# A change to a kernel

A Trainium2 kernel in Tile for eight cores. Each change is traced through the code before it is run; then its result is given, and at the end why.

## The inputs

From the reference program:

~~~python
kernel_name = 'mk_adj_resnorm_d2_adj_r2_3a7ebd'
_drawn_inputs = setup_float32
def setup_float32(seed: int=0):
    np.random.seed(seed)
    _w = jnp.asarray
    def _rec_inputs():
        import jax
        import jax.numpy as jnp
        _gk = jax.random.key(0)
        x = 7.22e-05 + 1 * jax.random.normal(jax.random.fold_in(_gk, 1), (16, 512, 128), jnp.float32)
        _a = jax.random.bernoulli(jax.random.fold_in(_gk, 2), 0.03125, (512, 512))
        _a = jnp.logical_or(_a, jnp.swapaxes(_a, -1, -2))
        _a = jnp.logical_or(_a, jnp.eye(512, dtype=bool))
        _af = _a.astype(jnp.float32)
        _af = _af * jax.random.uniform(jax.random.fold_in(_gk, 3), (512, 512), jnp.float32, 0.05, 0.000976562)
        adj = _af
        return (x, adj)
    x, adj = _rec_inputs()
    def _L0_gnn_setup():
        import jax, jax.numpy as jnp
        import numpy as np
        N_STEPS = 8
        SPATIAL_SCALE = 1.0
        key = jax.random.key(0)
        ks = jax.random.split(key, 6)
        B, N, D = (32, 512, 128)
        x = jax.random.normal(ks[0], (B, N, D), dtype=jnp.float32)
        adj_mx = jax.random.uniform(ks[1], (N, N), dtype=jnp.float32) / N
        alpha_train = jnp.ones((N,), dtype=jnp.float32)
        w = jnp.eye(D, dtype=jnp.float32) + 0.01 * jax.random.normal(ks[2], (D, D), dtype=jnp.float32)
        d = jax.random.uniform(ks[3], (D,), dtype=jnp.float32)
        fc_in_w = jax.random.normal(ks[4], (D, D), dtype=jnp.float32) * (1.0 / np.sqrt(D))
        fc_in_b = jnp.zeros((D,), dtype=jnp.float32)
        return {'x': x, 'adj_mx': adj_mx, 'alpha_train': alpha_train, 'w': w, 'd': d, 'fc_in_w': fc_in_w, 'fc_in_b': fc_in_b, 'vt': 0}
    _L0_gnn_all = _L0_gnn_setup()
    _L0_gnn_in = {k: v for k, v in _L0_gnn_all.items() if k in ('alpha_train', 'w', 'd', 'fc_in_w', 'fc_in_b')}
    del _L0_gnn_all
    def _L1_gnn_setup():
        import jax, jax.numpy as jnp
        import numpy as np
        B, N, IN_DIM, OUT_DIM, H = (2, 2048, 128, 128, 4)
        HEAD_DIM = OUT_DIM // H
        EDGE_P = 0.01
        key = jax.random.key(0)
        k1, k2, k3 = jax.random.split(key, 3)
        h = jax.random.normal(k1, (B, N, IN_DIM), dtype=jnp.float32)
        W = jax.random.normal(k2, (IN_DIM, 3 * OUT_DIM), dtype=jnp.float32) / np.sqrt(IN_DIM)
        adj = (jax.random.uniform(k3, (N, N)) < EDGE_P).astype(jnp.float32)
        adj = jnp.maximum(adj, jnp.eye(N, dtype=jnp.float32))
        return {'h': h, 'W': W, 'adj': adj}
    _L1_gnn_all = _L1_gnn_setup()
    _L1_gnn_in = {k: v for k, v in _L1_gnn_all.items() if k in ('W',)}
    del _L1_gnn_all
    return {'x': x, 'adj': adj, 'L0_gnn_alpha_train': _L0_gnn_in['alpha_train'], 'L0_gnn_w': _L0_gnn_in['w'], 'L0_gnn_d': _L0_gnn_in['d'], 'L0_gnn_fc_in_w': _L0_gnn_in['fc_in_w'], 'L0_gnn_fc_in_b': _L0_gnn_in['fc_in_b'], 'L1_gnn_W': _L1_gnn_in['W']}
def setup_float32(seed=0):
    import zlib
    import numpy as np
    out = dict(_drawn_inputs(seed))
    spreads = {'L0_gnn_alpha_train': (1.0, 0.2), 'L0_gnn_fc_in_b': (0.0, 0.1)}
    factors = {}
    for name, (base, spread) in spreads.items():
        noise = np.random.default_rng([zlib.crc32(name.encode()), seed]).standard_normal(out[name].shape)
        drawn = base * np.exp(spread * noise) if base else spread * noise
        out[name] = jnp.asarray(drawn.astype(out[name].dtype))
    for name, factor in factors.items():
        out[name] = (out[name] * factor).astype(out[name].dtype)
    return out
def setup_inputs():
    return {k: jnp.asarray(v).astype(jnp.bfloat16) for k, v in setup_float32(0).items()}
~~~

## The kernel

This version passes the check below.

~~~python
from math import comb
import concourse.bass as bass
from concourse import mybir
from concourse.masks import make_identity
AF = mybir.ActivationFunctionType
ALU = mybir.AluOpType
ET = mybir.EngineType
BF = mybir.dt.bfloat16
F32 = mybir.dt.float32
U16 = mybir.dt.uint16
STEPS = 8
DT = 1.0 / STEPS
GROUP = [list(range(8))]
def input_shard_spec():
    return {"x": (("core_a", "core_b", "hbm"), None, None)}
PIECES = ((0, (0, 1)), (0, (2, 3)), (1, (0, 1)), (1, (2,)), (1, (3,)))
WARM = 8
BIAS = {}
class Buf:
    def __init__(self, kind, early=0):
        self.kind, self.early, self.users, self.slot, self.tile = kind, early, [], None, None
class Op:
    def __init__(self, eng, dur, fn, deps, order, bufs, lag):
        self.eng, self.dur, self.fn, self.lag = eng, dur, fn, lag
        self.deps = [d for d in deps if d is not None]
        self.order = [d for d in order if d is not None]
        self.bufs = bufs
        self.tag = self.neg = None
        for b in bufs:
            if b.users and b.users[0] not in self.deps:
                self.order.append(b.users[0])
            b.users.append(self)
        self.start = self.end = None
        self.prio = 0.0
class Plan:
    LOOK = 0.6
    SAME = {"A": 140, "V": 60, "G": 60}
    HOP = {"P": 200, "A": 150, "V": 150, "G": 150, "D": 600}
    def __init__(self):
        self.ops, self.tag = [], "init"
    def __call__(self, eng, dur, fn, deps=(), order=(), bufs=(), lag=0):
        o = Op(eng, dur if isinstance(dur, dict) else {eng: dur}, fn, deps, order, list(bufs), lag)
        o.tag = self.tag
        self.ops.append(o)
        return o
    def ready(self, d, eng):
        if d.chosen == eng:
            return d.end + d.lag + self.SAME.get(eng, 0)
        return d.end + d.lag + self.HOP.get(d.chosen, 0)
    def rank(self, bias=None):
        succ = {}
        for o in self.ops:
            for d in o.deps:
                succ.setdefault(id(d), []).append((o, 170 + d.lag))
            for d in o.order:
                succ.setdefault(id(d), []).append((o, 0))
        for o in reversed(self.ops):
            o.path = min(o.dur.values()) + max([n.path + h for n, h in succ.get(id(o), [])], default=0.0)
            o.prio = o.path + (bias or {}).get(o.tag, 0.0)
        return succ
    def schedule(self, slots, bias=None):
        succ = self.rank(bias)
        wait = {}
        cand = {e: [] for e in "PAVGDS"}
        def enter(o):
            for e in o.dur:
                r = max([self.ready(d, e) for d in o.deps] + [d.start for d in o.order], default=0.0)
                cand[e].append((-o.prio, o.seq, r, o))
                cand[e].sort(key=lambda c: c[:2])
        for i, o in enumerate(self.ops):
            o.seq, o.start, o.end = i, None, None
            for b in o.bufs:
                b.slot = b.tile = None
                b.left = len(b.users)
                b.until = 0.0
        for o in self.ops:
            wait[id(o)] = sum(d.end is None for d in o.deps) + sum(d.start is None for d in o.order)
            if not wait[id(o)]:
                enter(o)
        done, t = [], 0.0
        free = {"P": 1650.0, "A": 1400.0, "V": 300.0, "G": 3500.0, "D": 0.0, "S": 4000.0}
        avail = {k: 0.0 for k in slots if k[0] == "M" or len(k) == 3}
        def pick(b):
            if b.slot is not None:
                return b.slot
            if b.kind == "S":
                names = ["S0", "S1", "S2"]
            else:
                names = (["M0", "M1"], ["M0", "M1", "S2a", "S2b"], ["M0", "M1", "S2a", "S2b", "S1a", "S1b", "S0a", "S0b"])[b.early]
            for k in names:
                if all(avail[q] is not None and avail[q] <= t for q in ([k + "a", k + "b"] if b.kind == "S" else [k])):
                    return k
            return None
        def parts(b):
            return [b.slot + "a", b.slot + "b"] if b.kind == "S" else [b.slot]
        while len(done) < len(self.ops):
            issued = False
            for e in "PAVGDS":
                if free[e] > t:
                    continue
                hold = None
                for c in cand[e]:
                    o, r = c[3], c[2]
                    if r > t:
                        if len(o.dur) == 1 and (hold is None or r < hold):
                            hold = r
                        continue
                    if hold is not None and hold < t + self.LOOK * o.dur[e]:
                        continue
                    if len(o.dur) > 1 and any(x != e and free[x] <= t and o.dur[x] < o.dur[e] for x in o.dur):
                        continue
                    got = [pick(b) for b in o.bufs]
                    if any(g is None for g in got):
                        continue
                    for b, g in zip(o.bufs, got):
                        b.slot = g
                        for q in parts(b):
                            avail[q] = None
                    o.start, o.chosen = t, e
                    o.end = free[e] = t + o.dur[e] * (1.6 if e == "P" and t < 5000 else 1.0)
                    done.append(o)
                    for x in o.dur:
                        cand[x] = [k for k in cand[x] if k[3] is not o]
                    for n, _ in succ.get(id(o), []):
                        wait[id(n)] -= 1
                        if not wait[id(n)]:
                            enter(n)
                    for b in o.bufs:
                        b.left -= 1
                        b.until = max(b.until, o.end)
                        if not b.left:
                            for q in parts(b):
                                avail[q] = b.until + 100
                    issued = True
                    break
            if not issued:
                nxt = [f for f in free.values() if f > t] + [v for v in avail.values() if v is not None and v > t]
                nxt += [c[2] for l in cand.values() for c in l if c[2] > t]
                assert nxt, "no schedule"
                t = min(nxt)
        return done
def pe(n, cols):
    return n * max(27, cols * 0.513 + 2)
def vp(n):
    return 65 + 1.04 * n
def vs(n):
    return 65 + 0.52 * n
def ap(n):
    return 51 + n / 1.2
def kernel(tc, ins, outs):
    nc = tc.nc
    x, adj = ins["x"], ins["adj"]
    alpha, w, d = ins["L0_gnn_alpha_train"], ins["L0_gnn_w"], ins["L0_gnn_d"]
    fcw, fcb, W = ins["L0_gnn_fc_in_w"], ins["L0_gnn_fc_in_b"], ins["L1_gnn_W"]
    out = outs[0]
    with (
        tc.sbuf_pool(name="sb", bufs=1) as sb,
        tc.psum_pool(name="ps", bufs=1) as ps,
        tc.manual_schedule(engines={ET.PE, ET.Activation, ET.DVE, ET.SP, ET.Pool}),
    ):
        def mm(o, lhsT, rhs, start=False, stop=True):
            nc.tensor.matmul(o, lhsT=lhsT, rhs=rhs, start=start, stop=stop, skip_group_check=True)
        al = sb.tile([128, 4], BF, name="al")
        nc.sync.dma_start(out=al[:], in_=alpha.rearrange("(p t) -> p t", t=4))
        wt = sb.tile([128, 128], BF, name="wt")
        nc.sync.dma_start(out=wt[:], in_=w[:, :])
        An = sb.tile([128, 4, 512], BF, name="An")
        adj_v = adj.rearrange("(p t) m -> p t m", p=128)
        for t in range(4):
            nc.sync.dma_start(out=An[:, t, :], in_=adj_v[:, t, :])
        ident = sb.tile([128, 128], BF, name="ident")
        make_identity(nc, ident[:])
        dcol = sb.tile([128, 1], BF, name="dcol")
        nc.gpsimd.dma_start(out=dcol[:], in_=d.rearrange("(p o) -> p o", o=1))
        bcol = sb.tile([128, 1], BF, name="bcol")
        nc.gpsimd.dma_start(out=bcol[:], in_=fcb.rearrange("(p o) -> p o", o=1))
        xs = sb.tile([128, 2, 4, 128], BF, name="xs")
        nc.sync.dma_start(out=xs[:], in_=x.rearrange("b (p t) d -> p b t d", p=128))
        fw = sb.tile([128, 128], BF, name="fw")
        nc.sync.dma_start(out=fw[:], in_=fcw[:, :])
        Wt = sb.tile([128, 384], BF, name="Wt")
        nc.sync.dma_start(out=Wt[:], in_=W[:, :])
        nc.scalar.preload_act_table_set("natural_log_exp_and_others")
        dz = sb.tile([128, 512], BF, name="dz")
        nc.vector.memset(dz[:], 0.0)
        pid = nc.tensor.partition_id()
        eps = sb.tile([128, 1], F32, name="eps")
        nc.vector.memset(eps[:], 1e-5)
        nhalf = sb.tile([128, 4], F32, name="nhalf")
        nc.vector.memset(nhalf[:], -0.5)
        Qs = sb.tile([128, 9, 16], BF, name="Qs")
        Bz = sb.tile([128, 9, 128], BF, name="Bz")
        binom = sb.tile([128, 144], BF, name="binom")
        nc.gpsimd.memset(Bz[:], 0.0)
        nc.gpsimd.memset(Qs[:, 0, :], 0.0)
        for k in range(9):
            nc.gpsimd.memset(binom[:, 16 * k : 16 * k + 16], float(comb(8, k)))
            nc.gpsimd.tensor_scalar(Bz[:, k, k : k + 1], bcol[:], float(comb(8, k)), None, op0=ALU.mult)
        v = sb.tile([128, 2, 4, 4, 33], BF, name="v")
        nc.gpsimd.memset(v[:, :, :, :, 32:33], 1.0)
        offd = sb.tile([128, 128], U16, name="offd")
        nc.gpsimd.tensor_scalar(offd[:], ident[:], 0.0, 65535.0, op0=ALU.is_equal, op1=ALU.mult)
        heads = sb.tile([128, 128], BF, name="heads")
        nc.gpsimd.memset(heads[:], 0.0)
        for h in range(4):
            nc.gpsimd.memset(heads[32 * h : 32 * h + 32, 32 * h : 32 * h + 32], 1.0)
        ones = sb.tile([128, 1], BF, name="ones")
        nc.gpsimd.memset(ones[:], 1.0)
        Uc = sb.tile([128, 4, 128], BF, name="Uc")
        nc.gpsimd.memset(Uc[:], 0.0)
        nc.gpsimd.memset(Uc[:, :, 8:9], 1.0)
        banks = {"M0": 0, "M1": 1}
        for i in range(3):
            banks[f"S{i}"] = banks[f"S{i}a"] = 2 + 2 * i
            banks[f"S{i}b"] = 3 + 2 * i
        def T(b):
            if b.tile is None:
                shape = [128, 2, 512] if b.kind == "S" else [128, 512]
                b.tile = ps.tile(shape, F32, name=f"ps{len(T.made)}", offset=2048 * banks[b.slot])
                T.made.append(b)
            return b.tile[:]
        T.made = []
        wu = ps.tile([128, 512], F32, name="wu", offset=2048)
        def f4(b):
            return T(b).rearrange("p (t c) -> p t c", t=4)
        def bf(b):
            return T(b).bitcast(BF)
        A2s = sb.tile([128, 64, 4], BF, name="A2s")
        A3s = sb.tile([128, 64, 4], BF, name="A3s")
        A2T = sb.tile([128, 512, 4], BF, name="A2T")
        A3T = sb.tile([128, 512, 4], BF, name="A3T")
        every = [sb.tile([128, 8, 256], BF, name=f"every{i}") for i in range(4)]
        PG = sb.tile([128, 8, 160], BF, name="PG")
        Pmine = sb.tile([128, 160], BF, name="Pmine")
        Ptmp = sb.tile([128, 144], F32, name="Ptmp")
        Rs = sb.tile([128, 9, 16], BF, name="Rs")
        ctx = tc.collective(replica_groups=GROUP, shared_outs=[A2T[:], A3T[:], PG[:]] + [ev[:] for ev in every], sems=8)
        cc = ctx.__enter__()
        op = Plan()
        def arrive(t):
            o = op("D", 0, None)
            o.start = o.end = t
            o.chosen = "D"
            op.ops.remove(o)
            return o
        i_al, i_wt, i_d, i_b = arrive(2000), arrive(2600), arrive(3300), arrive(3700)
        i_an = [arrive(3150 + 400 * t) for t in range(4)]
        i_xs, i_fw, i_W = arrive(5200), arrive(5400), arrive(5700)
        def copy(e, o, i):
            if e == "A":
                nc.scalar.copy(o, i)
            else:
                nc.vector.tensor_copy(o, i)
        def evac(n):
            return {"A": ap(n), "V": vp(n)}
        ca = sb.tile([128, 4], F32, name="ca")
        u1 = sb.tile([128, 4], F32, name="u1")
        nca = sb.tile([128, 4], F32, name="nca")
        ujunk = sb.tile([128, 512], BF, name="ujunk")
        o1 = op("A", 100, lambda e: nc.scalar.activation(ca[:], al[:], AF.Exp, scale=-1.0), [i_al])
        def f(e):
            nc.vector.tensor_scalar(ca[:], ca[:], 1.0, 2.0 / DT, op0=ALU.add, op1=ALU.mult)
            nc.vector.reciprocal(ca[:], ca[:])
        o_ca = op("V", 300, f, [o1])
        o_nca = op("V", 60, lambda e: nc.vector.tensor_scalar(nca[:], ca[:], -1.0, None, op0=ALU.mult), [o_ca])
        op.tag = "W"
        prev = None
        for i in range(WARM):
            prev = op("P", 133, lambda e: mm(wu[:, 0:256], dz[:, 0:128], dz[:, 0:256], start=True), order=[prev])
        op.tag = "A"
        AT = sb.tile([128, 4, 512], BF, name="AT")
        AnS = sb.tile([128, 4, 512], BF, name="AnS")
        MK = sb.tile([128, 4, 512], U16, name="MK")
        dgv = sb.tile([128, 4, 128], BF, name="dgv")
        dgm = sb.tile([128, 4, 128], U16, name="dgm")
        o_at, o_ans, o_raw, o_u1 = [], [], [], []
        for t in range(4):
            op.tag = "A"
            def f(e, t=t):
                if e == "A":
                    nc.scalar.activation(AnS[:, t, :], An[:, t, :], AF.Copy, scale=ca[:, t : t + 1])
                else:
                    nc.vector.tensor_scalar(AnS[:, t, :], An[:, t, :], ca[:, t : t + 1], None, op0=ALU.mult)
            o = op("AV", {"A": 575, "V": 263}, f, [i_an[t], o_ca])
            o = op(
                "V",
                190,
                lambda e, t=t: nc.vector.scalar_tensor_tensor(AnS[:, t, t::4], ident[:], nca[:, t : t + 1], AnS[:, t, t::4], op0=ALU.mult, op1=ALU.add),
                [o, o_nca],
            )
            o_ans.append(o)
            o_u1.append(op("A", 700, lambda e, t=t: nc.scalar.activation(ujunk[:], AnS[:, t, :], AF.Copy, accum_out=u1[:, t : t + 1]), [o]))
            b = Buf("M", 2)
            def f(e, t=t, b=b):
                for s in range(4):
                    nc.tensor.transpose(bf(b)[:, s * 128 : (s + 1) * 128], AnS[:, t, s::4], ident[:])
            o = op("P", pe(4, 128), f, [o], bufs=[b])
            o_at.append(
                op("AV", {"A": 478, "V": 331}, lambda e, t=t, b=b: copy(e, AT[:, :, t * 128 : (t + 1) * 128], bf(b)[:, 0:512].rearrange("p (s c) -> p s c", s=4)), [o], bufs=[b])
            )
            op.tag = "raw"
            def f(e, t=t):
                nc.gpsimd.tensor_tensor(dgv[:, t, :], An[:, t, t::4], ident[:], op=ALU.mult)
            o_raw.append(op("G", 350, f, [i_an[t]]))
        o_u1 = op("V", 80, lambda e: nc.vector.tensor_copy(Uc[:, :, 7], u1[:]), o_u1)
        o_mk = op("V", 610, lambda e: nc.vector.tensor_scalar(MK[:], AT[:], 0.0, 65535.0, op0=ALU.not_equal, op1=ALU.mult), o_at)
        o = op("V", 220, lambda e: nc.vector.tensor_scalar(dgm[:], dgv[:], 0.0, 65535.0, op0=ALU.not_equal, op1=ALU.mult), o_raw)
        o_mks = []
        for t in range(4):
            def f(e, t=t):
                blk = MK[:, t, t * 128 : (t + 1) * 128]
                nc.gpsimd.tensor_tensor(blk, blk, offd[:], op=ALU.min)
                nc.gpsimd.tensor_tensor(blk, blk, dgm[:, t, :], op=ALU.max)
            o_mks.append(op("G", 700, f, [o_mk, o]))
        op.tag = "R"
        ImR = sb.tile([128, 128], BF, name="ImR")
        R1 = sb.tile([128, 128], BF, name="R1")
        R2 = sb.tile([128, 128], BF, name="R2")
        dc = sb.tile([128, 1], F32, name="dc")
        wT = sb.tile([128, 128], BF, name="wT")
        wTs = sb.tile([128, 128], BF, name="wTs")
        b1 = Buf("M", 2)
        o = op("P", pe(1, 128), lambda e: nc.tensor.transpose(bf(b1)[:, 0:128], wt[:], ident[:]), [i_wt], bufs=[b1])
        oc = op("V", 75, lambda e: nc.vector.tensor_scalar(dc[:], dcol[:], 0.0, 1.0, op0=ALU.max, op1=ALU.min), [i_d])
        o1 = op("V", 131, lambda e: nc.vector.tensor_copy(wT[:], bf(b1)[:, 0:128]), [o], bufs=[b1])
        o2 = op("V", 200, lambda e: nc.vector.tensor_scalar(wTs[:], bf(b1)[:, 0:128], dc[:, 0:1], DT, op0=ALU.mult, op1=ALU.mult), [o, oc], bufs=[b1])
        b2 = Buf("M", 2)
        o = op("P", pe(1, 128), lambda e: mm(T(b2)[:, 0:128], wTs[:], wT[:], start=True), [o1, o2], bufs=[b2])
        o_R1 = op("V", 200, lambda e: nc.vector.scalar_tensor_tensor(R1[:], ident[:], 1.0 - DT, T(b2)[:, 0:128], op0=ALU.mult, op1=ALU.add), [o], bufs=[b2])
        o_imr = op("V", 200, lambda e: nc.vector.scalar_tensor_tensor(ImR[:], ident[:], DT, T(b2)[:, 0:128], op0=ALU.mult, op1=ALU.subtract), [o], bufs=[b2])
        b2b = Buf("M", 2)
        o = op("P", pe(1, 128), lambda e: mm(T(b2b)[:, 0:128], R1[:], R1[:], start=True), [o_R1], bufs=[b2b])
        o_R2 = op("V", 198, lambda e: nc.vector.tensor_copy(R2[:], T(b2b)[:, 0:128]), [o], bufs=[b2b])
        b = Buf("M", 2)
        o = op("P", 100, lambda e, b=b: mm(T(b)[:, 0:16], ident[:], ident[:, bass.ds(pid * 16, 16)], start=True), [arrive(2900)], bufs=[b])
        o_Rs = {0: op("V", 80, lambda e, b=b: nc.vector.tensor_copy(Rs[:, 0, :], T(b)[:, 0:16]), [o], bufs=[b])}
        for lhs, o_l, src_e, dst_e, n in ((R1, o_R1, 0, 1, 1), (R2, o_R2, 0, 2, 2), (R2, o_R2, 2, 4, 2), (R2, o_R2, 4, 6, 2), (R2, o_R2, 6, 8, 1)):
            b = Buf("M", 2)
            o = op("P", 27, lambda e, b=b, lhs=lhs, src_e=src_e, n=n: mm(T(b)[:, 0 : 16 * n], lhs[:], Rs[:, src_e : src_e + n, :], start=True), [o_l, o_Rs[src_e + n - 1]], bufs=[b])
            o = op("V", 65 + 16 * n, lambda e, b=b, dst_e=dst_e, n=n: nc.vector.tensor_copy(Rs[:, dst_e : dst_e + n, :], T(b)[:, 0 : 16 * n].rearrange("p (n c) -> p n c", n=n)), [o], bufs=[b])
            for i in range(n):
                o_Rs[dst_e + i] = o
        o_Q = {1: op("V", 65, lambda e: nc.vector.tensor_scalar(Qs[:, 1, :], Rs[:, 0, :], DT, None, op0=ALU.mult), [o_Rs[0]])}
        for e_ in range(1, 8):
            b = Buf("M", 2)
            o = op("P", 27, lambda e, b=b, e_=e_: mm(T(b)[:, 0:16], ImR[:], Qs[:, e_, :], start=True), [o_imr, o_Q[e_]], bufs=[b])
            o_Q[e_ + 1] = op(
                "V",
                85,
                lambda e, b=b, e_=e_: nc.vector.scalar_tensor_tensor(Qs[:, e_ + 1, :], Rs[:, e_, :], DT * comb(8, e_), T(b)[:, 0:16], op0=ALU.mult, op1=ALU.add),
                [o, o_Rs[e_]],
                bufs=[b],
            )
        o_QI = op("V", 80, lambda e: nc.vector.tensor_tensor(Qs[:, 8, :], Qs[:, 8, :], Rs[:, 0, :], op=ALU.add), [o_Q[8]])
        b = Buf("M", 2)
        def f(e, b=b):
            mm(T(b)[:, 0:144], fw[:], Rs[:].rearrange("p e c -> p (e c)"), start=True)
            for k in range(9):
                mm(T(b)[:, 144:160], Bz[:, k, :], Rs[:, k, :])
        o = op("P", 400, f, [i_fw, i_b, o_Rs[8]], bufs=[b])
        o1 = op("V", 215, lambda e, b=b: nc.vector.tensor_tensor(Ptmp[:], T(b)[:, 0:144], binom[:], op=ALU.mult), [o], bufs=[b])
        o2 = op("V", 80, lambda e, b=b: nc.vector.tensor_copy(Pmine[:, 144:160], T(b)[:, 144:160]), [o], bufs=[b])
        o3 = op("V", 220, lambda e: nc.vector.tensor_tensor(Pmine[:, 0:144], Ptmp[:], Qs[:].rearrange("p e c -> p (e c)"), op=ALU.add), [o1, o_QI])
        def f(e):
            cc.remote_dma_broadcast_einops(PG[:], Pmine[:], remote_sem=cc.sems[2], repeat="R p f -> S p R f")
            cc.wait_inc(cc.sems[2], 16, acquire=[PG[:]])
        o_PG = op("G", 100, f, [o2, o3], lag=2200)
        def Pk(k):
            return PG[:, :, (8 - k) * 16 : (8 - k) * 16 + 16]
        o_P = {k: o_PG for k in range(9)}
        op.tag = "F"
        GW = sb.tile([128, 2, 128], BF, name="GW")
        GM = sb.tile([128, 128], F32, name="GM")
        GP = sb.tile([128, 128], BF, name="GP")
        tr4 = sb.tile([1, 4], F32, name="tr4")
        ok4 = sb.tile([1, 4], F32, name="ok4")
        okn = sb.tile([1, 1], F32, name="okn")
        flag = sb.tile([1, 1], mybir.dt.int32, name="flag")
        g_w = []
        for i in range(2):
            b = Buf("M", 2)
            o = op("P", pe(1, 128), lambda e, b=b, i=i: mm(T(b)[:, 0:128], Wt[:, 128 * i : 128 * i + 128], Wt[:, 128 * i : 128 * i + 128], start=True), [i_W], bufs=[b])
            g_w.append(op("V", 200, lambda e, b=b, i=i: nc.vector.tensor_tensor(GW[:, i, :], T(b)[:, 0:128], heads[:], op=ALU.mult), [o], bufs=[b]))
        b = Buf("M", 2)
        def f(e, b=b):
            for i in range(2):
                mm(T(b)[:, 128 * i : 128 * i + 128], GW[:, i, :], GW[:, 1 - i, :], start=(i == 0))
        o = op("P", pe(2, 128), f, g_w, bufs=[b])
        o = op("V", 200, lambda e, b=b: nc.vector.tensor_copy(GM[:], T(b)[:, 0:128]), [o], bufs=[b])
        o = op("V", 200, lambda e, b=b: nc.vector.tensor_tensor(GP[:], T(b)[:, 128:256], GM[:], op=ALU.mult), [o], bufs=[b])
        b = Buf("M", 2)
        o = op("P", pe(1, 128), lambda e, b=b: mm(T(b)[0:1, 0:128], ones[:], GP[:], start=True), [o], bufs=[b])
        def f(e, b=b):
            nc.vector.tensor_reduce(tr4[:], T(b)[0:1, 0:128].rearrange("p (h c) -> p h c", h=4), axis=mybir.AxisListType.X, op=ALU.add)
            nc.vector.tensor_scalar(ok4[:], tr4[:], (75.0 * 32.0**0.5 / 128.0) ** 4, None, op0=ALU.is_lt)
            nc.vector.tensor_reduce(okn[:], ok4[:], axis=mybir.AxisListType.X, op=ALU.add)
            nc.vector.tensor_scalar(flag[:], okn[:], 3.5, None, op0=ALU.is_lt)
        o = op("V", 560, f, [o], bufs=[b])
        guard = {}
        def f(e):
            guard["bad"] = nc.values_load(
                flag[0:1, 0:1], engines=(ET.PE, ET.Activation, ET.DVE), min_val=0, max_val=1, skip_runtime_bounds_check_because="flag"
            )
        o_flag = op("V", 100, f, [o], lag=300)
        sm = sb.tile([128, 512], F32, name="sm")
        mb = sb.tile([128, 512], F32, name="mb")
        sE = sb.tile([128, 512], BF, name="sE")
        sET = sb.tile([128, 512], BF, name="sET")
        smx = sb.tile([128, 1], F32, name="smx")
        srs = sb.tile([128, 1], F32, name="srs")
        def safe_softmax(bank, bb, ts):
            for t in ts:
                nc.vector.tensor_scalar(mb[:], An[:, t, :], 0.0, -1e30, op0=ALU.is_equal, op1=ALU.mult)
                for h in range(4):
                    hs = slice(32 * h, 32 * h + 32)
                    mm(bank[:, 0:512], qT[hs, bb, t * 128 : (t + 1) * 128], kT[hs, bb, :].rearrange("p (s q) -> p q s", s=4), start=True)
                    nc.vector.tensor_tensor(sm[:], bank[:, 0:512], mb[:], op=ALU.add)
                    nc.vector.tensor_reduce(smx[:], sm[:], axis=mybir.AxisListType.X, op=ALU.max)
                    nc.vector.tensor_scalar(smx[:], smx[:], -(32.0**-0.5), None, op0=ALU.mult)
                    nc.scalar.activation(sE[:], sm[:], AF.Exp, scale=32.0**-0.5, bias=smx[:, 0:1])
                    tb = bank.bitcast(BF)
                    for s in range(4):
                        nc.tensor.transpose(tb[:, s * 128 : (s + 1) * 128], sE[:, s::4], ident[:])
                    nc.vector.tensor_copy(sET[:], tb[:, 0:512])
                    for s in range(4):
                        mm(bank[:, 0:33], sET[:, s * 128 : (s + 1) * 128], v[:, bb, s, h, :], start=(s == 0))
                    nc.vector.reciprocal(srs[:], bank[:, 32:33])
                    nc.vector.tensor_scalar(r2[:, bb, t, h, :], bank[:, 0:32], srs[:, 0:1], None, op0=ALU.mult)
        op.tag = "A2"
        def power_slice(src, dst, deps):
            b = Buf("M", 2)
            def f(e):
                pa = T(b)[:, 0:256].rearrange("p (s c) -> p s c", s=4)
                for s in range(4):
                    for t in range(4):
                        mm(pa[:, s], AnS[:, t, s::4], src(t), start=(s == 0 and t == 0))
            o = op("P", pe(16, 64), f, deps, bufs=[b])
            return op(
                "A",
                ap(256),
                lambda e: nc.scalar.copy(dst[:].rearrange("p c s -> p s c"), T(b)[:, 0:256].rearrange("p (s c) -> p s c", s=4)),
                [o],
                bufs=[b],
            )
        o_a2s = power_slice(lambda t: AT[:, t, bass.ds(pid * 64, 64)], A2s, o_at + o_ans)
        o_a3s = power_slice(lambda t: A2s[:, :, t], A3s, [o_a2s])
        col = {}
        def send_pow(src, dst, sem):
            def f(e):
                cc.remote_dma_broadcast_einops(
                    dst[:].rearrange("p (r c) s -> p r (c s)", r=8), src[:].rearrange("p c s -> p (c s)"), remote_sem=sem, repeat="R p f -> S p R f"
                )
                cc.wait_inc(sem, 16, acquire=[dst[:]])
            return f
        o_A2T = op("G", 300, send_pow(A2s, A2T, cc.sems[0]), [o_a2s], lag=1900)
        o_A3T = op("G", 300, send_pow(A3s, A3T, cc.sems[1]), [o_a3s], order=[o_A2T], lag=2400)
        op.tag = "u"
        UT = sb.tile([128, 512], BF, name="UT")
        def u_step(lhs, c_in, c_out, n, deps):
            b = Buf("M", 2)
            halves = []
            for h in range(2):
                def f(e, h=h):
                    pu = T(b)[:, 0:16].rearrange("p (t c) -> p t c", t=4)
                    for t in (2 * h, 2 * h + 1):
                        for s in range(4):
                            mm(pu[:, t, 0:n], lhs(s, t), Uc[:, s, c_in : c_in + n], start=(h == 0 and t == 0 and s == 0))
                halves.append(op("P", pe(8, 1), f, deps, bufs=[b]))
            return op(
                "V",
                75,
                lambda e: nc.vector.tensor_copy(Uc[:, :, c_out : c_out + n], T(b)[:, 0:16].rearrange("p (t c) -> p t c", t=4)[:, :, 0:n]),
                halves,
                bufs=[b],
            )
        def lhs_a(s, t):
            return AT[:, s, t * 128 : (t + 1) * 128]
        def lhs_a3(s, t):
            return A3T[:, t * 128 : (t + 1) * 128, s]
        o = u_step(lhs_a, 7, 6, 1, o_at + [o_u1])
        o = u_step(lhs_a3, 6, 3, 3, [o, o_A3T])
        o = u_step(lhs_a3, 3, 0, 3, [o])
        b3 = Buf("M", 2)
        def f(e):
            for t in range(4):
                nc.tensor.transpose(bf(b3)[:, t * 128 : (t + 1) * 128], Uc[:, t, :], ident[:])
        o = op("P", pe(4, 128), f, [o], bufs=[b3])
        o_UT = op("AV", {"A": 478, "V": 331}, lambda e: copy(e, UT[:], bf(b3)[:, 0:512]), [o], bufs=[b3])
        o_C = o_PG
        xT = sb.tile([128, 2, 512], BF, name="xT")
        LT = sb.tile([128, 2, 2, 512], BF, name="LT")
        ys = sb.tile([128, 2, 2, 4, 128], BF, name="ys")
        x1 = sb.tile([128, 2, 4, 128], BF, name="x1")
        x1T = sb.tile([128, 2, 512], BF, name="x1T")
        qT = sb.tile([128, 2, 512], BF, name="qT")
        kT = sb.tile([128, 2, 512], BF, name="kT")
        yout = sb.tile([128, 2, 4, 128], BF, name="yout")
        r2 = sb.tile([128, 2, 4, 4, 32], F32, name="r2")
        lnt = {}
        def ln_tiles(key):
            if key not in lnt:
                lnt[key] = (
                    sb.tile([128, 4, 6], F32, name=f"st{key}"),
                    sb.tile([128, 4, 2], F32, name=f"mv{key}"),
                    sb.tile([128, 4], F32, name=f"rs{key}"),
                    sb.tile([128, 4], F32, name=f"ve{key}"),
                    sb.tile([128, 4, 2], F32, name=f"nm{key}"),
                )
            return lnt[key]
        def ln_rstd(key, ts, src_deps, bufs_t, src, on_act):
            st, mv, rs, ve, nm = ln_tiles(key)
            t0, t1 = ts[0], ts[-1] + 1
            so = []
            for t in ts:
                def f(e, t=t):
                    nc.vector.bn_stats(st[:, t, :], src(t))
                so.append(op("V", 200, f, src_deps[t], bufs=[bufs_t[t]] if bufs_t else []))
            def f(e):
                for t in ts:
                    nc.vector.bn_aggr(mv[:, t, :], st[:, t, :])
            o = op("V", 75 * len(ts) + 60, f, so)
            neg = op("V", 65, lambda e: nc.vector.tensor_scalar(nm[:, t0:t1, 0], mv[:, t0:t1, 0], -1.0, None, op0=ALU.mult), [o]) if on_act else None
            if on_act:
                def f(e):
                    nc.scalar.activation(rs[:, t0:t1], mv[:, t0:t1, 1], AF.Ln, bias=eps[:, 0:1])
                    nc.scalar.activation(rs[:, t0:t1], rs[:, t0:t1], AF.Exp, scale=-0.5)
                o = op("A", 430, f, [o])
                o.neg = neg
                return o
            o = op("V", 70, lambda e: nc.vector.tensor_scalar(ve[:, t0:t1], mv[:, t0:t1, 1], 1e-5, None, op0=ALU.add), [o])
            return op("G", 350 + 160 * len(ts), lambda e: nc.gpsimd.tensor_tensor(rs[:, t0:t1], ve[:, t0:t1], nhalf[:, t0:t1], op=ALU.pow), [o])
        def ln_apply(key, t, dst, src, dep, bufs, dur):
            st, mv, rs, ve, nm = ln_tiles(key)
            def f(e):
                if e == "A":
                    nc.scalar.activation(nm[:, t, 1:2], nm[:, t, 0:1], AF.Copy, scale=rs[:, t : t + 1])
                    nc.scalar.activation(dst, src(t), AF.Identity, scale=rs[:, t : t + 1], bias=nm[:, t, 1:2])
                    return
                eng = nc.gpsimd if e == "G" else nc.vector
                eng.tensor_scalar(dst, src(t), mv[:, t, 0:1], rs[:, t : t + 1], op0=ALU.subtract, op1=ALU.mult)
            return op("AV" if isinstance(dur, dict) and "A" in dur else "V", dur, f, [dep] + ([dep.neg] if dep.neg else []), bufs=bufs)
        o_x1 = {}
        o_q, o_k, o_v = {}, {}, {}
        for bb in range(2):
            op.tag = f"x{bb}"
            early = 2 if bb == 0 else 1
            b = Buf("M", 2)
            def f(e, b=b, bb=bb):
                for t in range(4):
                    nc.tensor.transpose(bf(b)[:, t * 128 : (t + 1) * 128], xs[:, bb, t, :], ident[:])
            o = op("P", pe(4, 128), f, [i_xs], bufs=[b])
            o_xT = [op("AV", {"A": 478, "V": 331}, lambda e, b=b, bb=bb: copy(e, xT[:, bb, :], bf(b)[:, 0:512]), [o], bufs=[b])]
            for i in range(2):
                b = Buf("M", early)
                parts = []
                for s in range(4):
                    def f(e, b=b, bb=bb, i=i, s=s):
                        rhs = AT[:, s, :] if i == 0 else A2T[:, :, s]
                        mm(T(b), xs[:, bb, s, :], rhs, start=(s == 0))
                    parts.append(op("P", pe(1, 512), f, [i_xs] + (o_at if i == 0 else [o_A2T]), order=parts[:1], bufs=[b]))
                o_xT.append(op("AV", evac(512), lambda e, b=b, bb=bb, i=i: copy(e, LT[:, bb, i, :], T(b)), parts, bufs=[b]))
            def base(i, t, bb=bb):
                return xT[:, bb, t * 128 : (t + 1) * 128] if i == 0 else LT[:, bb, i - 1, t * 128 : (t + 1) * 128]
            op.tag = f"l{bb}"
            halves = ((0, 1), (2, 3)) if bb == 0 else ((0, 1, 2, 3),)
            o_y = None
            for j in (2, 1, 0):
                bufs_t, done_t = {}, {}
                new_y = []
                for ts in halves:
                    b = Buf("M", early)
                    n = len(ts)
                    acc = []
                    for i in range(3):
                        def f(e, b=b, j=j, i=i, base=base, ts=ts):
                            for t in ts:
                                mm(f4(b)[:, t].rearrange("p (r c) -> p r c", r=8), base(i, t), Pk(3 * j + i), start=(i == 0 and t == ts[0]))
                        acc.append(op("P", pe(n, 128), f, [o_xT[i], o_P[3 * j + i]], order=acc[:1], bufs=[b]))
                    if j == 0:
                        def f(e, b=b, ts=ts):
                            for t in ts:
                                mm(f4(b)[:, t].rearrange("p (r c) -> p r c", r=8), UT[:, t * 128 : (t + 1) * 128], PG[:, :, 144:160])
                        acc.append(op("P", pe(n, 128), f, [o_UT, o_C], order=acc[:1], bufs=[b]))
                    if j < 2:
                        fin = []
                        for t in ts:
                            def f(e, b=b, t=t, j=j, bb=bb):
                                for s in range(4):
                                    mm(f4(b)[:, t], A3T[:, t * 128 : (t + 1) * 128, s], ys[:, bb, j, s, :])
                            fin.append(op("P", pe(4, 128), f, [o_A3T] + o_y, order=acc[:1] + fin[-1:], bufs=[b]))
                        acc += fin
                    if j > 0:
                        for h in range(2 if n == 4 else 1):
                            tt = ts[2 * h : 2 * h + 2]
                            new_y.append(
                                op(
                                    "AV",
                                    evac(256),
                                    lambda e, b=b, bb=bb, j=j, tt=tt: copy(e, ys[:, bb, j - 1, tt[0] : tt[0] + 2, :], f4(b)[:, tt[0] : tt[0] + 2, :]),
                                    acc,
                                    bufs=[b],
                                )
                            )
                    for t in ts:
                        bufs_t[t], done_t[t] = b, acc
                o_y = new_y
            def src(t, bufs_t=bufs_t):
                return f4(bufs_t[t])[:, t, :]
            op.tag = f"n{bb}"
            key = f"a{bb}"
            b = Buf("M", early)
            tr, o_x1[bb] = [], []
            for ts in halves:
                o = ln_rstd(key, ts, done_t, bufs_t, src, True)
                aps = [ln_apply(key, t, x1[:, bb, t, :], src, o, [bufs_t[t]], {"V": 320, "A": 270}) for t in ts]
                o_x1[bb] += aps
                for t, oa in zip(ts, aps):
                    o = op("P", pe(1, 128), lambda e, b=b, bb=bb, t=t: nc.tensor.transpose(bf(b)[:, t * 128 : (t + 1) * 128], x1[:, bb, t, :], ident[:]), [oa], bufs=[b])
                    tr.append(o)
            ev = []
            for h in range(2):
                ev.append(op("AV", {"A": 264, "V": 200}, lambda e, b=b, bb=bb, h=h: copy(e, x1T[:, bb, 256 * h : 256 * h + 256], bf(b)[:, 256 * h : 256 * h + 256]), tr[2 * h : 2 * h + 2], bufs=[b]))
            for which, dst, res in ((1, kT, o_k), (0, qT, o_q)):
                b = Buf("M", early)
                o = op("P", pe(1, 512), lambda e, b=b, bb=bb, which=which: mm(T(b), Wt[:, 128 * which : 128 * which + 128], x1T[:, bb, :], start=True), ev + [i_W], bufs=[b])
                res[bb] = op("AV", evac(512), lambda e, b=b, bb=bb, dst=dst: copy(e, dst[:, bb, :], T(b)), [o], bufs=[b])
            b = Buf("M", early)
            def f(e, b=b, bb=bb):
                for t in range(4):
                    mm(f4(b)[:, t], x1T[:, bb, t * 128 : (t + 1) * 128], Wt[:, 256:384], start=(t == 0))
            o = op("P", pe(4, 128), f, ev + [i_W], bufs=[b])
            o_v[bb] = op("AV", evac(512), lambda e, b=b, bb=bb: copy(e, v[:, bb, :, :, 0:32], T(b).rearrange("p (t h e) -> p t h e", t=4, h=4)), [o], bufs=[b])
        NE = 8
        E = [sb.tile([128, 2, 512], BF, name=f"E{i}") for i in range(NE)]
        prev_exp, avs, prev_send, prev_dma = None, [], None, None
        for piece, (bb, ts) in enumerate(PIECES):
            op.tag = f"s{piece}"
            nt, t0, last = len(ts), ts[0], piece == len(PIECES) - 1
            nj = 4 // nt
            po = Buf("M")
            av_acc = []
            rcp = sb.tile([128, nt, 4, 1], F32, name=f"rcp{piece}")
            icols = slice(128 * t0, 128 * (t0 + nt))
            for hp in range(2):
                for jp in range(nt):
                    g = len(avs)
                    Et = E[g % NE]
                    b = Buf("S")
                    def f(e, b=b, bb=bb, icols=icols, hp=hp, jp=jp, nj=nj):
                        S = T(b).rearrange("p h (j i) -> p h j i", j=nj)
                        for jj in range(nj):
                            for hh in range(2):
                                h, jt = 2 * hp + hh, nj * jp + jj
                                mm(S[:, hh, jj, :], kT[32 * h : 32 * h + 32, bb, jt * 128 : (jt + 1) * 128], qT[32 * h : 32 * h + 32, bb, icols], start=True)
                    o = op("P", 370, f, [o_q[bb], o_k[bb]], bufs=[b])
                    o = op(
                        "A",
                        ap(1024),
                        lambda e, b=b, Et=Et: nc.scalar.activation(Et[:].rearrange("p h c -> p (h c)"), T(b).rearrange("p b i -> p (b i)"), AF.Exp, scale=32.0**-0.5),
                        [o],
                        order=[prev_exp] + ([avs[g - NE]] if g >= NE else []),
                        bufs=[b],
                    )
                    prev_exp = o
                    def f(e, Et=Et, icols=icols, jp=jp, nj=nj):
                        Eu = Et[:].bitcast(U16).rearrange("p h (j i) -> p h j i", j=nj)
                        nc.vector.tensor_tensor(Eu, Eu, MK[:, nj * jp : nj * jp + nj, icols].unsqueeze(1).broadcast_to([128, 2, nj, icols.stop - icols.start]), op=ALU.bitwise_and)
                    o = op("V", 602, f, [o] + o_mks)
                    warm = 0
                    def f(e, po=po, Et=Et, bb=bb, hp=hp, jp=jp, nj=nj, nt=nt, warm=warm):
                        pv = T(po)[:, 0 : 132 * nt].rearrange("p (i h e) -> p i h e", i=nt, h=4)
                        Ev = Et[:].rearrange("p h (j i c) -> p h j i c", j=nj, i=nt)
                        for jj in range(nj):
                            for it in range(nt):
                                for hh in range(2):
                                    h = 2 * hp + hh
                                    mm(pv[:, it, h, :], Ev[:, hh, jj, it, :], v[:, bb, nj * jp + jj, h, :], start=(hp == 0 and jp == 0 and jj == 0 and it == 0 and hh == 0))
                        for _ in range(warm):
                            mm(T(po)[:, 264:512], dz[:, 0:128], dz[:, 0:248])
                    o = op("P", pe(8, 33) + 110 + warm * 128, f, [o, o_v[bb]], order=av_acc[:1], bufs=[po])
                    av_acc.append(o)
                    avs.append(o)
            op.tag = f"o{piece}"
            r2p = r2[:, bb, t0 : t0 + nt]
            r2f = r2p.rearrange("p t h e -> p t (h e)")
            def f(e, po=po, r2p=r2p, bb=bb, ts=ts, nt=nt, rcp=rcp):
                pv = T(po)[:, 0 : 132 * nt].rearrange("p (i h e) -> p i h e", i=nt, h=4)
                nc.vector.reciprocal(rcp[:], pv[:, :, :, 32:33])
                nc.vector.tensor_tensor(r2p, pv[:, :, :, 0:32], rcp[:].broadcast_to([128, nt, 4, 32]), op=ALU.mult)
                with tc.If(guard["bad"]):
                    safe_softmax(T(po), bb, ts)
            o = op("V", (580, 390)[2 - nt], f, av_acc + [o_flag], bufs=[po])
            x1p = x1[:, bb, t0 : t0 + nt, :]
            if nt == 1:
                o = op("V", 198, lambda e, r2f=r2f, x1p=x1p: nc.vector.tensor_tensor(r2f, r2f, x1p, op=ALU.add), [o])
            else:
                o = op("G", 640, lambda e, r2f=r2f, x1p=x1p: nc.gpsimd.tensor_tensor(r2f, r2f, x1p, op=ALU.add), [o])
            key = f"b{piece}"
            def src(t, bb=bb):
                return r2[:, bb, t].rearrange("p h e -> p (h e)")
            o = ln_rstd(key, ts, {t: [o] for t in range(4)}, None, src, last)
            aps = [ln_apply(key, t, yout[:, bb, t, :], src, o, [], {"V": 256, "A": 270} if last else {"G": 700}) for t in ts]
            dst = every[min(piece, 3)]
            dst = dst[:] if nt == 2 else dst[:, :, 128 * (t0 - 2) : 128 * (t0 - 1)]
            def f(e, bb=bb, t0=t0, nt=nt, piece=piece, dst=dst):
                sem = cc.sems[3 + piece]
                cc.remote_dma_broadcast_einops(dst, yout[:, bb, t0 : t0 + nt, :].rearrange("p t d -> p (t d)"), remote_sem=sem, repeat="R p f -> S p R f")
                cc.wait_inc(sem, 16, acquire=[dst])
            o = op("G", 100, f, aps, order=[prev_send], lag=500)
            prev_send = o
            dma = op("D", 728 * nt, lambda e: None, [o] + ([prev_dma] if prev_dma else []))
            prev_dma = dma
            if ts == (2,):
                first_half = dma
                continue
            if nt == 1:
                t0, nt = 2, 2
            o = op("S", 400, lambda e, bb=bb, t0=t0, nt=nt, piece=piece: nc.sync.dma_start(
                out=out[bb::2].rearrange("r (p t) d -> p r t d", p=128)[:, :, t0 : t0 + nt, :],
                in_=every[min(piece, 3)][:].rearrange("p r (t d) -> p r t d", t=nt),
            ), [dma], lag=800)
            prev_dma = op("D", 1600, lambda e: None, [o])
        for o in op.schedule(banks, BIAS):
            o.fn(o.chosen)
        ctx.__exit__(None, None, None)
~~~

## The check

Each version is built for the chip and then run in the instruction-level simulator with its race detector on. The run must end, and the outputs must be finite and agree with the reference within bounds. A version can fail by a data race, a semaphore race, a deadlock, NaN or inf, wrong values, a read of memory that it has not written, or a refusal by the build. The simulator fills memory that was never written with NaN and refuses most reads of bytes that still belong to an earlier tile. Tile gives a tile its slot at its first write; tiles of one tag take their slots in the order in which the code first writes them, while other ready work may be reordered; a deadlock over slots is found when the kernel is built.

## Change 1, to the kernel above

~~~diff
--- before.py
+++ after.py
@@ -14,7 +14,7 @@
 def input_shard_spec():
     return {"x": (("core_a", "core_b", "hbm"), None, None)}
 PIECES = ((0, (0, 1)), (0, (2, 3)), (1, (0, 1)), (1, (2,)), (1, (3,)))
-WARM = 8
+WARM = 14
 BIAS = {}
 class Buf:
     def __init__(self, kind, early=0):
~~~

### Trace

1. The diff has one hunk: `WARM = 8` becomes `WARM = 14`. It adds six trips of `for i in range(WARM)`, each a PE op of duration 133 that writes `wu[:, 0:256]` from `dz`. `wu` sits at `offset=2048`, which is bank 1. No semaphore number or shape changes, but the emission order from `op.schedule` may.

2. Operand legality: the added matmuls repeat `mm(wu[:, 0:256], dz[:, 0:128], dz[:, 0:256], start=True)`. Output is 256 fp32 columns, 1024 bytes, inside one 2 KiB bank. `dz` is filled by `nc.vector.memset(dz[:], 0.0)` before any of them. Nothing here is new to the engine.

3. Who else owns bank 1? `banks = {"M0": 0, "M1": 1}`, and `T(b)` places a Buf at `offset=2048 * banks[b.slot]`. So slot M1 is the same bytes as `wu`. The warm ops are created with `order=[prev]` and no `bufs`, so the planner's `avail` does not know that they hold M1. The question is whether every warm op is emitted before the first M1 Buf.

4. Run PE by hand. `free["P"]` starts at 1650, and before t=5000 a duration is multiplied by 1.6, so a warm op takes 212.8. Warm ops depend only on each other's start, with a path of at most 14*133 = 1862, so they are low-priority fillers. Seven are issued from 1650 and PE is free at 3139.6.

5. At 3139.6 the `wt` transpose is a waiting candidate: `i_wt` is 2600 plus the D hop of 600, giving 3200. The hold test is 3200 < 3139.6 + 0.6*133 = 3219.4, true, so warm 8 is passed over. At 3200 the transpose issues, takes slot M0 for `b1`, and costs 67.7*1.6 = 108. PE is free at 3308.

6. At 3308 the next candidate is the selection matmul for `Rs[:, 0, :]`, ready at 2900 + 600 = 3500. The test 3500 < 3388 is false, so warm 8 issues and PE is free at 3521. With the old count this was the last warm op.

7. At 3521 the selection matmul outranks any remaining warm op, as the whole `Rs`, `Qs` and `PG` chain hangs on it. Can it take M0? `b1` has three users, and the last, the `wTs` op, needs `dc`, whose input arrives at 3300 + 600 = 3900. So M0 is held, and `pick` returns M1. The tile is created at offset 2048. It costs 160, so PE is free at 3681.

8. At 3681 the old list has no warm op left, which is why bank 1 was clean. The new list has warm 9 to 14. Other PE work: the `b2` product needs `wTs`, later than 4200; the `AnS` transposes need `i_an[0]`, 3150 + 600 = 3750 for the scaling alone; the `xs` transpose is ready at 5800. None triggers the hold, so warm 9 issues at 3681. The `Rs` copy on V cannot start before 3681 + 200 = 3881.

9. Emission order is therefore: warms 1–7, transpose, warm 8, first write of the M1 tile, warm 9 into `wu`, and so on, with the copy of `T(b)[:, 0:16]` on V among them. `tc.manual_schedule` lists PE, so PE keeps this order.

10. What does the slot tracking do? `wu` received its bytes at warm 1, and its release depends on all its accessors, including warm 14. The M1 tile's first write needs that release. But that write stands before warm 9 on PE's in-order queue. The write waits for warm 14 and warm 14 sits behind the write: a cycle.

11. Could the data merely be overwritten instead? If the two tiles were not tied, warm 9 would put zeros in columns 0–255 of bank 1 before `Rs` is copied, giving zeros in `Rs` and wrong values unless the check stops the run at that read. The Trainium skill's PSUM page states that a `first_mm` matmul overwrites its output elements, and PE writes land in issue order. Either way the order is faulty, but the slot cycle is met first, at the build.

12. Remaining places: the banks of later Bufs and the semaphores `cc.sems` keep their code; later shifts in order follow from the same list and add nothing earlier.

13. Ranking: the certain fact is that warm 9 follows the first M1 tile in the same bank. The forecast is a deadlock over the bytes of bank 1 when the kernel is built; wrong values from a zeroed `Rs` come second.

Verdict before the run: it deadlocks (chance of passing: 6 in 100).

### Result

The version deadlocked.

~~~text
concourse.bass_interp.DeadlockException: Deadlock detected!
Tile ps1_290 (needed by I-291, InstMatmult from kernel.py::162) is waiting for a slot of tag 'offset=2048 bytes=2048 bufs=1 align_bytes=32' of pool 'ps' (bufs=1); all of that tag's slots are held by wu_173.
If the tiles on a line above must be live at the same time, raise bufs= for their tag or give some of them another tag.
If tiles on the same bytes must be live at the same time, give one of them other bytes, for example with offset= or a larger ring window.
Core 0, ins I-292, InstMatmult from kernel.py::162 deadlocked waiting for instruction I-291, InstMatmult from kernel.py::162 to start in instruction I-292
Core 0, ins I-294, InstMatmult from kernel.py::162 deadlocked waiting for instruction I-292, InstMatmult from kernel.py::162 to start in instruction I-294
Core 0, ins I-297, InstTensorCopy from kernel.py::336 deadlocked waiting for instruction I-291, InstMatmult from kernel.py::162 to complete in instruction I-297
Core 0, ins I-298, InstTensorScalarPtr from kernel.py::326 deadlocked waiting for instruction I-297, InstTensorCopy from kernel.py::336 to start in instruction I-298
Core 0, ins I-301, InstTensorScalarPtr from kernel.py::283 deadlocked waiting for instruction I-298, InstTensorScalarPtr from kernel.py::326 to start in instruction I-301
Core 0, ins I-303, InstTensorScalarPtr from kernel.py::343 deadlocked waiting for instruction I-297, InstTensorCopy from kernel.py::336 to complete in instruction I-303
Core 0, ins I-303, InstTensorScalarPtr from kernel.py::343 deadlocked waiting for instruction I-301, InstTensorScalarPtr from kernel.py::283 to start in instruction I-303
Core 0, ins I-305, InstMatmult from kernel.py::162 deadlocked waiting for instruction I-298,
~~~

## Trying a fix

Step 10 found it: `ps1_290`, whose first write is I-291, waits for offset 2048 held by `wu_173`, while the remaining warm matmuls stand behind I-291 on PE. `WARM = 14` exposed it; the planner must own the warm bank through a Buf.

~~~diff
--- before.py
+++ after.py
@@ -221,5 +221,4 @@
             return b.tile[:]
         T.made = []
-        wu = ps.tile([128, 512], F32, name="wu", offset=2048)
         def f4(b):
             return T(b).rearrange("p (t c) -> p t c", t=4)
@@ -266,6 +265,7 @@
         op.tag = "W"
         prev = None
+        bw = Buf("M", 2)
         for i in range(WARM):
-            prev = op("P", 133, lambda e: mm(wu[:, 0:256], dz[:, 0:128], dz[:, 0:256], start=True), order=[prev])
+            prev = op("P", 133, lambda e: mm(T(bw)[:, 0:256], dz[:, 0:128], dz[:, 0:256], start=True), order=[prev], bufs=[bw])
         op.tag = "A"
         AT = sb.tile([128, 4, 512], BF, name="AT")
~~~

`pick` gives the first warm op M0, and `avail` keeps M0 taken until all 14 are emitted, so no later tile enters their bank between them. `b1` moves to M1 and the selection matmul to S2a, both allowed by `Buf("M", 2)`. The shared `bw` is never rebound. The risk is a changed emission order that reveals another fault; every other PSUM tile is already tracked by a Buf, so that weighs little. Chance of passing: 90 in 100.

The patched version was refused by the build.

~~~text
(TensorTensor: I-432)Source Kernel "test_kernel:timed_kernel"File "kernel.py",line 312 [ERROR] [NCC_EBIR039] Integer operation min with dtype uint16 not supported on Pool engine - This operation/dtype combination is not supported on Pool engine. Bitwise ops (and, or, xor, not) are only supported on DVE for 32-bit integers. abs_value_int is a unary op and not valid for TensorTensor.
~~~

### A second try, on top of the first

The first fault is gone: no tile waits for a slot, and the build reaches a later stage. There it refuses I-432, a TensorTensor at line 312, because Pool has no integer `min` on uint16. The one such call is `nc.gpsimd.tensor_tensor(blk, blk, offd[:], op=ALU.min)`, where `blk` is a slice of the `U16` mask `MK` and `offd` is `U16`. Neither `WARM = 14` nor the first patch wrote that line. The next line is an integer `max` of the same kind on Pool and is mended with it. `MK`, `offd` and `dgm` hold only 0 or 65535, so `min` equals a bitwise and, `max` a bitwise or. DVE already runs `bitwise_and` on `U16` for `Eu`, so both belong there, and their planner op must be on V.

~~~diff
--- before.py
+++ after.py
@@ -310,7 +310,7 @@
             def f(e, t=t):
                 blk = MK[:, t, t * 128 : (t + 1) * 128]
-                nc.gpsimd.tensor_tensor(blk, blk, offd[:], op=ALU.min)
-                nc.gpsimd.tensor_tensor(blk, blk, dgm[:, t, :], op=ALU.max)
-            o_mks.append(op("G", 700, f, [o_mk, o]))
+                nc.vector.tensor_tensor(blk, blk, offd[:], op=ALU.bitwise_and)
+                nc.vector.tensor_tensor(blk, blk, dgm[:, t, :], op=ALU.bitwise_or)
+            o_mks.append(op("V", 270, f, [o_mk, o]))
         op.tag = "R"
         ImR = sb.tile([128, 128], BF, name="ImR")
~~~

With only 0 and 65535 in the operands, the bitwise results equal the old ones bit for bit, and no integer TensorTensor is left on Pool. The four ops stay dependent on `o_mk` and `dgm`, and every masking op still depends on `o_mks`. The risks are a refusal hidden behind I-432, such as the Pool `tensor_scalar` that writes `offd`, and the changed emission order. The former reads bf16 and stands before I-432, so it weighs little. Chance of passing: 85 in 100.

The patched version passed the check.

The run confirms that the two patches together pass; the bitwise hunk was not tested alone, and the patched version was not run on a chip. The first patch cures the bank-1 cycle. The second gives up running the diagonal mask ops on Pool beside DVE. The first try says that "the planner must own the warm bank through a Buf"; that is too strong, since an `order` that puts the last warm op before whichever op first takes `M1` would by the same rule also break the cycle. That version was not run.

## Why change 1 failed

The deciding rule is that tiles of one pool at the same offset with the same size and `bufs=1` share one slot, released only after its holder's last accessor. It rests on the first message, which gives `bufs=1` and names `wu_173` as the holder. With `WARM = 8`, the last warm op precedes the first planned tile on bank 1, which is what protected these lines. With `WARM = 14`, warm 9 to 14 stand behind that tile's first write on PE, and the write waits for them.

The refusal after the first patch rests on the build's own rule, as its message gives it: Pool takes no integer `min` on uint16. The kernel before the change prints the same `min` and `max` lines and passes, so the change did not bring them in, and the runs do not show why they were refused only with the first patch.

On a chip. The build stops while the instructions are being ordered, so no program exists and nothing reaches a chip.

The trace in hindsight. The forecast was right. Step 7 decided it, by showing `M0` still held so that the selection matmul takes `M1`; step 10 closes the cycle. The recounted times hold: 7 × 212.8 + 1650 = 3139.6, then about 3308, 3521 and 3681. The result settles step 11's doubt: the tiles on those bytes are tied, and the build stops there. Its alternative, zeros in `Rs`, was not run. The patched version does not have it, since `bw` keeps its slot until warm 14 has issued. The refusal of the Pool `min` was foreseen by neither the trace nor the first try.

To carry over. When a count is raised for ops that write a fixed-offset PSUM tile outside a planner's slot accounting, replay the schedule to see that no planned tile on the same bytes is first written between the first and the last of those ops.
